# A change to a kernel

A Trainium2 kernel in raw Bass. Each change is traced through the code before it is run; then its result is given, and at the end why.

## The inputs

From the reference program:

~~~python
kernel_name = 'mk_flamingo_gated_d4_seqx_r8_05b618'
~~~

The reference program's inputs, by name, type and shape:

~~~text
x: float32 [8, 128, 128]
ctx_1024: float32 [8, 77, 128]
mask_BxSxS2_ik0: int32 [8, 128, 77]
mask_BxS2_if1: int32 [8, 77]
g_xattn: float32 [4]
g_ffn: float32 [4]
L0_xattn_Wq: float32 [128, 1024]
L0_xattn_Wk: float32 [128, 1024]
L0_xattn_Wv: float32 [128, 1024]
L0_xattn_Wo: float32 [1024, 128]
L0_ffn_w_router: float32 [8, 128]
L0_ffn_w_gate: float32 [256, 128]
L0_ffn_w_down: float32 [8, 128, 256]
L1_xattn_w_kv: float32 [128, 2048]
L1_xattn_w_q: float32 [128, 1024]
L1_xattn_w_out1: float32 [1024, 128]
L1_xattn_w_out2: float32 [128, 128]
L1_xattn_gamma: float32 [128]
L1_ffn_Wg: float32 [128, 8]
L1_ffn_bg: float32 [8]
L1_ffn_W1: float32 [8, 128, 256]
L1_ffn_b1: float32 [8, 256]
L1_ffn_W2: float32 [8, 256, 128]
L1_ffn_b2: float32 [8, 128]
L2_xattn_w_sim: float32 [384]
L2_xattn_b_sim: float32 [1]
L2_xattn_W_qv: float32 [512, 128]
L2_xattn_b_qv: float32 [128]
L2_ffn_gate_w: float32 [8, 128]
L2_ffn_gate_b: float32 [8]
L2_ffn_w1: float32 [8, 128, 512]
L2_ffn_b1: float32 [8, 512]
L2_ffn_w2: float32 [8, 512, 128]
L2_ffn_b2: float32 [8, 128]
L3_xattn_Wq: float32 [128, 128]
L3_xattn_Wk: float32 [128, 128]
L3_xattn_Wv: float32 [128, 128]
L3_xattn_Wo: float32 [128, 128]
L3_ffn_Wr: float32 [128, 8]
L3_ffn_br: float32 [8]
L3_ffn_ln_g: float32 [128]
L3_ffn_ln_b: float32 [128]
L3_ffn_W1: float32 [8, 128, 512]
L3_ffn_b1: float32 [8, 512]
L3_ffn_W2: float32 [8, 512, 128]
L3_ffn_b2: float32 [8, 128]
~~~

## The kernel

This version passes the check below. Parts that the changes do not touch are left out, as marked.

~~~python
from contextlib import ExitStack
import concourse.bass as bass
from concourse import mybir
F32 = mybir.dt.float32
I32 = mybir.dt.int32
ALU = mybir.AluOpType
ACT = mybir.ActivationFunctionType
AX_X = mybir.AxisListType.X
B = 8
S = 128
D = 128
K = 77
H = 16
G = 4
NG = H // G
E = 8
HALF = 4 * S
UNITS = 2 * E
CAPACITY = 160
NEG = -1.0e30
EPS = 1e-5
class Chain:
    def __init__(self, eng, sem):
        self.eng, self.sem, self.base, self.n = eng, sem, 0, 0
    def at(self, base):
        self.base, self.n = base, 0
    def __call__(self, instruction):
        instruction.then_inc(self.sem, 1)
        self.n += 1
        self.eng.wait_ge(self.sem, self.base + self.n)
def positive(value):
    return not isinstance(value, int) or value > 0
class Attention:
    BANK = {"S": (0,), "T": (1,), "A": (2,), "R": (3,), "Z": (3,), "Y": (3,), "F": (4, 5, 6, 7)}
    PROJECTED = BANK["F"]
# ... lines 36 to 41 left out
        def due(kind, n, group, ticks, place):
            tick = group + ticks
            late.setdefault((tick % NG, place), []).append((kind, n, tick // NG))
# ... lines 45 to 66 left out
    def bank(self, slot):
        return None if slot[0] in "XN" else self.BANK[slot[0]][slot[1] % len(self.BANK[slot[0]])]
    def there(self, slot, step):
        return not isinstance(step, int) or 0 <= step - slot[2] < B
    def before(self, bank, step):
        base = self.start[bank] + self.first[bank]
        if isinstance(step, int):
            return base + sum(self.bank(s) == bank and self.there(s, e) for e in range(step) for s in self.slots)
        one = self.before(bank, 1)
        return (step - 1) * self.each[bank] + one
    def use(self, kind, n, b):
        slot = next(s for s in self.slots if s[:2] == (kind, n))
        step, bank = b + slot[2], self.bank(slot)
        if isinstance(step, int) and step < 0:
            return bank, self.start[bank] + sum(self.bank(("F", f)) == bank for f in range(n))
        earlier = [s for s in self.slots[:self.slots.index(slot)] if self.bank(s) == bank and self.there(s, step)]
        return bank, self.before(bank, step) + len(earlier)
    def end(self):
        return [self.before(k, B + 1) for k in range(8)]
PROJECTIONS = {
# ... lines 87 to 90 left out
SPREAD = {0: (3, 3, 2, 2), 1: (2, 1, 1, 2), 3: (1, 0, 0, 1)}
HIDDEN_BLOCKS = {0: 2, 1: 2, 2: 4, 3: 4}
SHARED = 0
def build(nc, A, out):
    ctx = ExitStack()
    with ctx:
        def sb(name, shape, dt=F32):
            return ctx.enter_context(nc.sbuf_tensor(name, shape, dt))
        sems = {}
        def sem(name):
            if name not in sems:
                sems[name] = ctx.enter_context(nc.semaphore(name))
            return sems[name]
        P = [ctx.enter_context(nc.psum_tensor(f"bank{i}", [128, 512], F32)) for i in range(8)]
        x = sb("x", [S, B, D])
        xn = sb("xn", [S, B, D])
        xnT = sb("xnT", [D, B, S])
        cx = sb("cx", [K, B, D])
        cxT = sb("cxT", [D, B, K])
        ident = sb("ident", [128, 128])
        ones = sb("ones", [128, 128])
# ... lines 112 to 114 left out
        exponent = sb("exponent", [128, 8])
# ... lines 116 to 134 left out
        bsim = sb("bsim", [128, 1])
# ... lines 136 to 138 left out
        kM = [sb(f"kM{j}", [128, H, K]) for j in range(2)]
# ... lines 140 to 146 left out
        pT = [sb(f"pT{g}", [K, G, S]) for g in range(NG)]
# ... lines 148 to 157 left out
        NB = {0: 2, 1: 2, 2: 4, 3: 4}
# ... lines 159 to 164 left out
        col = {n: sb(f"c_{n}", [128, B]) for n in ("m1", "m2", "z", "rz", "km", "s")}
        combT = sb("combT", [E, B, S])
        c3 = sc[:, 0:2, :, :].rearrange("p a b k -> p (a b) k")
        c2 = sc[:, 2:4, :, :].rearrange("p a b k -> p (a b) k")
        aT = [sb(f"aT{j}", [K, S]) for j in range(2)]
        fq = qT[1]
        fm = yb
        fc = qT[0]
        sim = pr[:, 0:2, :, :].rearrange("p a b k -> p (a b) k")
        m8 = sb("m8", [S, B])
        nm8 = sb("nm8", [S, B])
        z8 = sb("z8", [S, B])
        mT = sb("mT", [B, S])
        row1 = sb("row1", [B, 4])
        bT = sb("bT", [S, B])
        hc = sb("hc", [D, B])
        filled = [sem(f"filled{i}") for i in range(8)]
        taken = [sem(f"taken{i}") for i in range(8)]
        uses, count, attn, ffn = {}, [0] * 8, {}, {}
        def plan_use(key, bank):
            uses[key] = (bank, count[bank])
            count[bank] += 1
        for b in range(B):
            plan_use(("cx", b), b)
        for n in range(4):
            plan_use(("turn", f"a{n}", 0), 6)
            plan_use(("turn", f"a{n}", 1), 7 if n == 2 else 3)
            if n == 2:
                for b in range(B):
                    plan_use(("sim", b), b % 2)
                    plan_use(("aT", b), 2 + b % 2)
                    plan_use(("hq", b), 4 + b % 2)
                plan_use("mT", 6)
                plan_use("bT", 7)
                plan_use("hc", 6)
# ... lines 200 to 227 left out
        def hidden_use(n, i, q, nb):
            if HIDDEN_BLOCKS[n] == 4:
                return nb, 4 * i + (ffn[n][nb] + q)
            bank = 2 * (q % 2) + nb
            return bank, 2 * i + (ffn[n][bank] + q // 2)
        def out_use(n, i, q):
            after_b2 = isinstance(i, int) and n != SHARED
            return 4 + q % 2, 2 * i + (ffn[n][4 + q % 2] + q // 2 + after_b2)
        def fill(pe, use):
            if positive(use[1]):
                pe.wait_ge(taken[use[0]], use[1])
            return P[use[0]]
        def read(eng, use):
            eng.wait_ge(filled[use[0]], use[1] + 1)
            return P[use[0]]
        def after(eng, use):
            eng.wait_ge(taken[use[0]], use[1] + 1)
        block = ctx.enter_context(nc.Block())
        def bc(ap, shape):
            return ap.to_broadcast(shape)
        loads = {}
        def loaded(eng, group):
            eng.wait_ge(sem("ld_" + group), loads[group])
        def row_of(ap):
            return ap.rearrange("(a n) -> a n", a=1)
        def all_rows(ap, n):
            return row_of(ap).to_broadcast([128, n])
        plan = []
        def want(group, dst, src):
            plan.append((group, dst, src))
            loads[group] = loads.get(group, 0) + 16
        for c_ in range(2):
            want(f"x{c_}", x[:, 4 * c_:4 * c_ + 4, :], A["x"][4 * c_:4 * c_ + 4].rearrange("b t d -> t b d"))
        want("cx", cx[:, :, :], A["ctx_1024"].rearrange("b t d -> t b d"))
        want("gates", gates[:, 0:4], all_rows(A["g_xattn"], 4))
        want("gates", gates[:, 4:8], all_rows(A["g_ffn"], 4))
        want("w0", w["L0v"][:, :], A["L0_xattn_Wv"])
        want("w0", w["L0q"][:, :], A["L0_xattn_Wq"])
        want("w0", w["L0qs"][:, :], A["L0_xattn_Wq_swapped"])
        want("w0", w["L0k"][:, :], A["L0_xattn_Wk"])
        want("w0", w["L0ks"][:, :], A["L0_xattn_Wk_swapped"])
        want("cos", cos[:, :], A["rope_cos"])
        want("cos", sin[:, :], A["rope_sin"])
        want("mask", maskI[:, :, :], A["mask_BxSxS2_ik0"].rearrange("b q k -> q b k"))
# ... lines 272 to 305 left out
        def _(sp):
            for group, dst, src in plan:
                sp.dma_start(dst, src).then_inc(sem("ld_" + group), 16)
            for n in range(4):
                with sp.Fori(1, E // 2) as i:
                    for j in range(2):
                        sp.wait_ge(filled[5], 2 * i + (ffn[n][5] + j - 1))
                        sp.dma_start(we[n][j][:, :], A[f"L{n}_experts"][bass.ds(2 * i + j, 1), :, :].rearrange("a p f -> (a p) f"))\
                          .then_inc(sem(f"ld_e{n}{j}"), 16)
            for c_ in range(2):
                after(sp, out_use(3, E // 2 - 1, 2 * c_ + 1))
                sp.dma_start(out[4 * c_:4 * c_ + 4].rearrange("b t d -> t b d"), x[:, 4 * c_:4 * c_ + 4, :])\
                  .then_inc(sem("stored"), 16)
            sp.wait_ge(sem("stored"), 32)
        def one(tile, b):
            return tile[:, bass.ds(b, 1), :].rearrange("p a n -> p (a n)")
        def own(st):
            return int(st in ("y1", "i3"))
        def norm_begin(v, c, st, lo, hi, src):
            o = own(st)
            for t in range(lo, hi):
                last = v.bn_stats(stats[o][:, t, :], src[:, t, :])
            c(last)
            for t in range(lo, hi):
                last = v.bn_aggr(mv[o][:, t, :], stats[o][:, t, :])
            c(last)
            v.tensor_scalar(ve[o][:, lo:hi], mv[o][:, lo:hi, 1], EPS, None, ALU.add).then_inc(sem(f"var_{st}"), hi - lo)
        rooted = []
        def norm_root(g, st, lo, hi):
            o = own(st)
            if rooted:
                g.wait_ge(*rooted[-1])
            rooted.append((sem(f"rstd_{st}"), hi))
            g.wait_ge(sem(f"var_{st}"), hi)
            g.tensor_tensor(rstd[o][:, lo:hi], ve[o][:, lo:hi], exponent[:, lo:hi], ALU.pow).then_inc(sem(f"rstd_{st}"), hi - lo)
        def norm_end(v, st, lo, hi, src, dst):
            o = own(st)
            v.wait_ge(sem(f"rstd_{st}"), hi)
            for t in range(lo, hi):
                v.tensor_scalar(dst[:, t, :], src[:, t, :], mv[o][:, t, 0:1], rstd[o][:, t:t + 1], ALU.subtract, ALU.mult)\
                 .then_inc(sem(f"out_{st}"), 1)
        def norm_half(v, c, st, c_, src, dst):
            norm_begin(v, c, st, 4 * c_, 4 * c_ + 4, src)
            norm_end(v, st, 4 * c_, 4 * c_ + 4, src, dst)
        def between_stages(n):
            return {1: ("y1", "f1"), 3: ("f3", "i3")}.get(n, (f"f{n}",))
# ... lines 352 to 370 left out
        def between_pool(g, n):
            norms = between_stages(n)
            for k in range(B + len(norms)):
                for stage, st in enumerate(norms):
                    if 0 <= k - stage < B:
                        norm_root(g, st, k - stage, k - stage + 1)
        def turn_tensor(pe, st, c_, src):
            use = uses["turn", st, c_]
            bank = fill(pe, use)
            for t in range(4):
                pe.wait_ge(sem(f"out_{st}"), 4 * c_ + t + 1)
                last = nc.tensor.transpose(bank[:, t * S:(t + 1) * S], src[:, 4 * c_ + t, :], ident[:, :])
            last.then_inc(filled[use[0]], 1)
        def turn_scalar(a, st, c_, dst):
            use = uses["turn", st, c_]
            bank = read(a, use)
            if st == "i3":
                nc.scalar.activation(dst[:, 4 * c_:4 * c_ + 4, :], bank[:, :].rearrange("p (t s) -> p t s", t=4),
                                     ACT.Identity, bias=lng[:, 1:2], scale=lng[:, 0:1]).then_inc(taken[use[0]], 1)
            else:
                nc.scalar.activation(dst[:, 4 * c_:4 * c_ + 4, :], bank[:, :].rearrange("p (t s) -> p t s", t=4),
                                     ACT.Copy).then_inc(taken[use[0]], 1)
        def rounds(eng, m, project, work, begun=lambda: None, extra=lambda step, tick: None):
            def step(s, parity):
                for k, slot in enumerate(m.slots):
                    if k and slot[0] == "S" and isinstance(s, int):
                        extra(s, slot[1] - 1)
                    if m.there(slot, s):
                        kind, n, late = slot
                        if kind == "F":
                            project(s + 1, 1 - parity, n)
                        else:
                            work(kind, n, s - late, (parity + late) % 2)
                if isinstance(s, int):
                    extra(s, NG - 1)
            for f in range(len(m.fills)):
                project(0, 0, f)
            begun()
            for s in (0, 1):
                step(s, s % 2)
            with eng.Fori(1, B // 2 - 1) as i:
                for j in range(2):
                    step(2 * i + j, j)
            for s in range(B - 2, B + 1):
                step(s, s % 2)
        def mha_tensor(pe, n):
            m = attn[n]
            def project(b, j, f):
                kind, part = m.fills[f]
                use = m.use("F", f, b)
                bank = fill(pe, use)
                xb, cxb = one(xnT, b), one(cxT, b)
                if kind == "v":
                    pe.wait_ge(sem(f"cb{n}"), b + 1)
                    width = 512 if m.wide else D
# ... lines 426 to 430 left out
                else:
                    rhs, width = (xb, S) if kind[0] == "q" else (cxb, K)
                    for i in range(4):
                        o = part * 512 + i * 128
                        last = nc.tensor.matmul(bank[:, i * width:(i + 1) * width], w[f"L{n}{kind}"][:, o:o + 128], rhs,
                                                start=True, stop=True)
                last.then_inc(filled[use[0]], 1)
            def projected(pe, b, values):
                for k in m.PROJECTED:
                    last = [f for f, (kind, _) in enumerate(m.fills) if (kind == "v") == values and m.bank(("F", f)) == k]
                    if last:
                        after(pe, m.use("F", last[-1], b))
            def work(kind, g, b, j):
                if kind not in "XN":
# ... lines 445 to 465 left out
                    elif kind == "T":
                        pe.wait_ge(sem(f"weights{n}" if m.wide else f"probs{n}"), NG * b + (g + 1))
                        for i in range(G):
                            last = nc.tensor.transpose(bank[0:K, i * S:(i + 1) * S], pr[:, g, i, :], ident[:, :])
# ... lines 470 to 490 left out
                    else:
# ... lines 492 to 495 left out
                        for i in range(blocks):
                            last = nc.tensor.matmul(bank[:, 0:D], oT[j][:, i, :], w[f"L{n}o"][:, i * D:(i + 1) * D],
                                                    start=i == 0, stop=i == blocks - 1)
                    last.then_inc(filled[use[0]], 1)
            def extra(s, tick):
                if (s, tick) == (1, NG - 1):
                    after(pe, uses["turn", f"a{n}", 1])
            loaded(pe, f"w{n}")
            after(pe, uses["turn", f"a{n}", 0])
            if n == 0:
                for b in range(B):
                    after(pe, uses["cx", b])
            rounds(pe, m, project, work, lambda: turn_tensor(pe, f"a{n}", 1, xn), extra)
        def mha_vector(v, c, n):
            m = attn[n]
            def project(b, j, f):
                kind, part = m.fills[f]
                use = m.use("F", f, b)
                if f == 0:
                    if positive(b):
                        for k in m.PROJECTED:
                            v.wait_ge(filled[k], m.before(k, b - 1))
                    v.tensor_scalar(cb[j][:, :], one(cxT, b), 1.0, None, ALU.mult).then_inc(sem(f"cb{n}"), 1)
                if n == 0 and kind != "v":
                    is_k, is_swapped = kind[0] == "k", kind.endswith("s")
                    pair, width = 2 * part + is_k, K if is_k else S
                    if not is_swapped:
                        done = 6 * b + {0: -2, 1: 0, 2: 1, 3: 3}[pair]
                        if positive(done):
                            v.wait_ge(sem("roped"), done)
                    bank = read(v, use)
                    table = (sin if is_swapped else cos)[:, 0:width].unsqueeze(1).to_broadcast([128, 4, width])
# ... lines 528 to 530 left out
                if n == 1 and kind == "k":
                    bank = read(v, use)
                    for e, done in ((0, sem("k_low")), (1, taken[use[0]])):
                        p_ = slice(64 * e, 64 * e + 64)
                        v.tensor_copy(kM[j][p_, 8 * part + e:8 * part + 8:2, :],
                                      bank[p_, 0:4 * K].rearrange("p (n t) -> p n t", n=4)).then_inc(done, 1)
            def work(kind, g, b, j):
                if kind not in "XN":
                    use = m.use(kind, g, b)
                    if kind == "S":
                        raw = read(v, use)[:, 0:G * K].rearrange("p (h k) -> p h k", h=G)
                        if m.masked:
                            bias = (bias0 if n == 0 else bias3)[:, bass.ds(b, 1), :].to_broadcast([S, G, K])
                            v.tensor_tensor(sc[:, g, :, :], raw, bias, ALU.add).then_inc(taken[use[0]], 1)
                            after(v, use)
                            raw = sc[:, g, :, :]
                        v.tensor_reduce(mx[:, g, :], raw, AX_X, ALU.max).then_inc(sem(f"max{n}"), 1)
                        v.wait_ge(sem(f"max{n}"), NG * b + (g + 1))
                        v.tensor_tensor(sc[:, g, :, :], raw, mx[:, g, :].unsqueeze(2).to_broadcast([S, G, K]), ALU.subtract)\
                         .then_inc(sem("shifted3" if n == 3 else "shifted0") if m.masked else taken[use[0]], 1)
                    if kind == "A" and not m.wide:
                        raw = read(v, use)[:, 0:G * 9].rearrange("p (h d) -> p h d", h=G)
                        v.reciprocal(rc[:, g, :], raw[:, :, 8]).then_inc(sem(f"inverse{n}"), 1)
                        v.wait_ge(sem(f"inverse{n}"), NG * b + (g + 1))
                        v.tensor_tensor(on[:, G * g * 8:G * (g + 1) * 8].rearrange("p (h d) -> p h d", h=G),
# ... lines 556 to 573 left out
            def extra(s, tick):
                if (s, tick) in places:
                    t = places.index((s, tick))
                    after(v, m.use("Y", 0, t))
                    between_vector(v, c, n, t)
# ... lines 579 to 581 left out
        def mha_scalar(a, n):
# ... lines 583 to 604 left out
            def work(kind, g, b, j):
# ... lines 606 to 611 left out
                elif kind != "N":
# ... lines 613 to 624 left out
                    if kind == "R":
                        bank = read(a, use)
                        nc.scalar.activation(oT[j][:, 0, :], bank[:, 0:S], ACT.Copy).then_inc(taken[use[0]], 1)
                    if kind == "Z":
                        bank = read(a, use)
                        nc.scalar.activation(zT[:, :], bank[:, 0:S], ACT.Relu).then_inc(taken[use[0]], 1)
            rounds(a, m, project, work, lambda: turn_scalar(a, f"a{n}", 1, xnT))
        def mha_pool(g_, n):
            m = attn[n]
            def project(b, j, f):
                kind, part = m.fills[f]
                use = m.use("F", f, b)
                if n == 0 and kind.endswith("s"):
                    is_k = kind[0] == "k"
                    pair, width = 2 * part + is_k, K if is_k else S
                    after(g_, m.use("F", f - 1, b))
                    after(g_, use)
                    r = rope[pair % 2]
                    done = 6 * b + (0, 1, 3, 4)[pair]
                    if positive(done):
                        g_.wait_ge(sem("roped"), done)
                    if not is_k:
                        g_.tensor_tensor(qT[j][:, 4 * part:4 * part + 4, :], r[:, 0, :, :], r[:, 1, :, :], ALU.add)\
                          .then_inc(sem("roped"), 1)
                    else:
                        for e in range(2):
                            p_ = slice(64 * e, 64 * e + 64)
                            if e:
                                g_.wait_ge(sem("roped"), done + 1)
                            g_.tensor_tensor(kM[j][p_, 8 * part + e:8 * part + 8:2, :], r[p_, 0, :, 0:K], r[p_, 1, :, 0:K], ALU.add)\
                              .then_inc(sem("roped"), 1)
                if kind == "qk":
                    after(g_, use)
                    g_.tensor_tensor(kM[j][:, :, :], k3[:, :].unsqueeze(1).to_broadcast([128, H, K]),
                                     headmask[:, :].unsqueeze(2).to_broadcast([128, H, K]), ALU.mult)\
                      .then_inc(sem("k_spread"), 1)
            if n != 1:
                rounds(g_, m, project, lambda *slot: None)
                g_.wait_ge(sem("roped") if n == 0 else sem("k_spread"), 6 * B if n == 0 else B)
        def coat_tensor(pe):
            loaded(pe, "w2")
            after(pe, uses["turn", "a2", 0])
            after(pe, uses["turn", "a2", 1])
            pe.wait_ge(sem("c3"), 2)
            for b in range(B):
                bank = fill(pe, uses["sim", b])
                nc.tensor.matmul(bank[:, 0:K], xnT[:, b, :], c3[:, b, :], start=True, stop=False)
                nc.tensor.matmul(bank[:, 0:K], ones[:, :], c2[:, b, :], start=False, stop=True).then_inc(filled[b % 2], 1)
                if b:
                    coat_turn(pe, b - 1)
            coat_turn(pe, B - 1)
            bank = fill(pe, uses["mT"])
            pe.wait_ge(sem("largest"), B)
            nc.tensor.transpose(bank[0:B, 0:S], m8[:, :], ident[:, :]).then_inc(filled[6], 1)
            bank = fill(pe, uses["bT"])
            pe.wait_ge(sem("token_weights"), 1)
            nc.tensor.transpose(bank[:, 0:B], mT[:, :], ident[0:B, 0:B]).then_inc(filled[7], 1)
            bank = fill(pe, uses["hc"])
            after(pe, uses["bT"])
            for b in range(B):
                last = nc.tensor.matmul(bank[:, b:b + 1], xn[:, b, :], bT[:, b:b + 1], start=True, stop=True)
            last.then_inc(filled[6], 1)
            for b in range(B):
                bank = fill(pe, uses["feat", b])
                pe.wait_ge(sem("by_bar"), b + 1)
                for i, feature in enumerate((xnT, fq, fm, fc)):
                    nc.tensor.matmul(bank[:, 0:D], feature[:, b, :], wqv[:, i, :], start=i == 0, stop=False)
                nc.tensor.matmul(bank[:, 0:D], ones[0:1, :], bqv[:, :], start=False, stop=True).then_inc(filled[6 + b % 2], 1)
        def coat_turn(pe, b):
            bank = fill(pe, uses["aT", b])
            pe.wait_ge(sem("a_weights"), b + 1)
            nc.tensor.transpose(bank[0:K, 0:S], sim[:, b, :], ident[:, :]).then_inc(filled[2 + b % 2], 1)
            bank = fill(pe, uses["hq", b])
            after(pe, uses["aT", b])
            nc.tensor.matmul(bank[:, 0:S], cx[:, b, :], aT[b % 2][:, :], start=True, stop=True).then_inc(filled[4 + b % 2], 1)
        def coat_scalar(a):
            for b in range(B):
                a.wait_ge(sem("largest_neg"), b + 1)
                nc.scalar.activation(sim[:, b, :], sim[:, b, :], ACT.Exp, bias=nm8[:, b:b + 1], accum_out=z8[:, b:b + 1])\
                  .then_inc(sem("a_exp"), 1)
                if b:
                    coat_take(a, b - 1)
            coat_take(a, B - 1)
            a.wait_ge(sem("row_max"), 1)
            nc.scalar.activation(mT[:, :], mT[:, :], ACT.Exp, bias=row1[:, 0:1], accum_out=row1[:, 1:2]).then_inc(sem("row_exp"), 1)
        def coat_take(a, b):
            bank = read(a, uses["aT", b])
            nc.scalar.activation(aT[b % 2][:, :], bank[0:K, 0:S], ACT.Copy).then_inc(taken[2 + b % 2], 1)
        def coat_vector(v, c):
            loaded(v, "w2")
            v.tensor_scalar(c3[:, :, :], cxT[:, :, :], wsim[:, 2:3], wsim[:, 0:1], ALU.mult, ALU.add).then_inc(sem("c3"), 1)
            v.tensor_scalar(c2[:, :, :], cxT[:, :, :], wsim[:, 1:2], None, ALU.mult).then_inc(sem("c3"), 1)
            def features(b):
                bank = read(v, uses["hq", b])
                c(v.tensor_copy(fq[:, b, :], bank[:, 0:S]))
                v.tensor_tensor(fm[:, b, :], bank[:, 0:S], xnT[:, b, :], ALU.mult).then_inc(taken[4 + b % 2], 1)
            def weights(b):
                v.wait_ge(sem("a_exp"), b + 1)
                c(v.reciprocal(col["rz"][:, b:b + 1], z8[:, b:b + 1]))
                v.tensor_scalar(sim[:, b, :], sim[:, b, :], col["rz"][:, b:b + 1], None, ALU.mult).then_inc(sem("a_weights"), 1)
            for b in range(B):
                bank = read(v, uses["sim", b])
                v.tensor_scalar(sim[:, b, :], bank[:, 0:K], bsim[:, 0:1], None, ALU.add).then_inc(taken[b % 2], 1)
                after(v, uses["sim", b])
                v.tensor_reduce(m8[:, b:b + 1], sim[:, b, :], AX_X, ALU.max).then_inc(sem("largest"), 1)
                v.wait_ge(sem("largest"), b + 1)
                v.tensor_scalar(nm8[:, b:b + 1], m8[:, b:b + 1], -1.0, None, ALU.mult).then_inc(sem("largest_neg"), 1)
                if b:
                    weights(b - 1)
                if b > 1:
                    features(b - 2)
            weights(B - 1)
            features(B - 2)
            features(B - 1)
            bank = read(v, uses["mT"])
            v.tensor_copy(mT[:, :], bank[0:B, 0:S]).then_inc(taken[6], 1)
            after(v, uses["mT"])
            v.tensor_reduce(row1[:, 0:1], mT[:, :], AX_X, ALU.max, negate=True).then_inc(sem("row_max"), 1)
            v.wait_ge(sem("row_exp"), 1)
            c(v.reciprocal(row1[:, 2:3], row1[:, 1:2]))
            v.tensor_scalar(mT[:, :], mT[:, :], row1[:, 2:3], None, ALU.mult).then_inc(sem("token_weights"), 1)
            bank = read(v, uses["bT"])
            v.tensor_copy(bT[:, :], bank[:, 0:B]).then_inc(taken[7], 1)
            bank = read(v, uses["hc"])
            v.tensor_copy(hc[:, :], bank[:, 0:B]).then_inc(taken[6], 1)
            after(v, uses["hc"])
            for b in range(B):
                v.tensor_scalar(fc[:, b, :], xnT[:, b, :], hc[:, b:b + 1], None, ALU.mult).then_inc(sem("by_bar"), 1)
            for b in range(B):
                bank = read(v, uses["feat", b])
                v.scalar_tensor_tensor(x[:, b, :], bank[:, 0:D], tg[:, 2:3], x[:, b, :], ALU.mult, ALU.add)\
                 .then_inc(taken[6 + b % 2], 1)
                if b:
                    after(v, uses["feat", b - 1])
                    between_vector(v, c, 2, b - 1)
            after(v, uses["feat", B - 1])
            between_vector(v, c, 2, B - 1)
            between_vector(v, c, 2, B)
        def part(i, q):
            return (q % 2, q // 2) if isinstance(i, int) and i else (q // 2, q % 2)
        def ffn_loop(eng, unit, biases=None):
            with eng.Fori(0, E // 2 - 1) as i:
                for q in range(4):
                    unit(i, q)
            if biases:
                biases()
            for q in range(4):
                unit(E // 2 - 1, q)
        def ffn_tensor(pe, n):
# ... lines 774 to 776 left out
            def hidden(i, q):
                j, c_ = part(i, q)
                if n != SHARED and (j, q) in ((0, 0), (1, 1), (1, 2)):
                    pe.wait_ge(sem(f"ld_e{n}{j}"), 16 * i + 16)
                weights = wg if n == SHARED else we[n][j]
                for nb in range(blocks):
                    use = hidden_use(n, i, q, nb)
                    bank = fill(pe, use)
                    nc.tensor.matmul(bank[:, :], weights[:, nb * 128:(nb + 1) * 128], src[:, 4 * c_:4 * c_ + 4, :],
                                     start=True, stop=True).then_inc(filled[use[0]], 1)
            def outputs(i, q):
                j, c_ = part(i, q)
# ... lines 789 to 805 left out
            def unit(i, q):
                if n != SHARED:
                    if q < 3:
                        hidden(i, q + 1)
                    elif not isinstance(i, int):
                        hidden(i + 1, 0)
                outputs(i, q)
# ... lines 813 to 858 left out
            def hidden(i, q):
                for nb in range(blocks):
                    use = hidden_use(n, i, q, nb)
                    bank = read(a, use)
                    if n == SHARED:
                        nc.scalar.activation(hT[q % 2][:, nb, :], bank[:, :], func).then_inc(taken[use[0]], 1)
                    else:
                        at = 2 * 128 * blocks + nb
                        nc.scalar.activation(hT[q % 2][:, nb, :], bank[:, :], func, bias=we[n][part(i, q)[0]][:, at:at + 1])\
                          .then_inc(taken[use[0]], 1)
            def unit(i, q):
                if q < 3:
                    hidden(i, q + 1)
                elif not isinstance(i, int):
                    hidden(i + 1, 0)
# ... lines 874 to 883 left out
                def biases():
                    for c_ in range(2):
                        bank = read(a, uses["combT", n, c_])
                        nc.scalar.activation(combT[:, 4 * c_:4 * c_ + 4, :], bank[0:E, :].rearrange("p (t s) -> p t s", t=4),
                                             ACT.Copy).then_inc(taken[6 + c_], 1)
                ffn_loop(a, unit, biases)
        def ffn_vector(v, c, n):
            s3 = small
            def wide(tile):
                return tile[:, :].unsqueeze(2).to_broadcast([128, B, E])
            def first_largest(values, largest, chosen):
                c(v.tensor_tensor(s3["eq"][:, :, :], values[:, :, :], wide(largest), ALU.is_equal))
                c(v.tensor_tensor(s3["eq"][:, :, :], s3["eq"][:, :, :], s3["pri"][:, :, :], ALU.mult))
                c(v.tensor_reduce(col["km"][:, :], s3["eq"][:, :, :], AX_X, ALU.max))
                c(v.tensor_tensor(chosen[:, :, :], s3["eq"][:, :, :], wide(col["km"]), ALU.is_equal))
# ... lines 899 to 917 left out
            else:
# ... lines 919 to 936 left out
                c(v.tensor_scalar(col["km"][:, :], col["km"][:, :], tg[:, 4 + n:5 + n], None, ALU.mult))
                v.tensor_tensor(s3["cb"][:, :, :], s3["ex"][:, :, :], wide(col["km"]), ALU.mult).then_inc(sem("combined"), 1)
            v.wait_ge(sem("combined"), n + 1)
            def unit(i, q):
# ... lines 941 to 959 left out
            def biases():
                for c_ in range(2):
                    use = uses["b2", n, c_]
                    bank = read(v, use)
                    v.wait_ge(taken[use[0]], use[1])
                    xs = x[:, 4 * c_:4 * c_ + 4, :]
                    v.tensor_tensor(xs, xs, bank[:, :].rearrange("p (t d) -> p t d", t=4), ALU.add).then_inc(taken[4 + c_], 1)
                if n == 2:
                    loaded(v, "w3")
                    c(v.tensor_scalar(bias3[:, :, :], validI[:, :, :], 0, NEG, ALU.is_equal, ALU.mult))
                    c(v.tensor_tensor(bias3[:, :, :], bias3[:, :, :], causal[:, :].unsqueeze(1).to_broadcast([S, B, K]), ALU.min))
            ffn_loop(v, unit, biases if n != SHARED else None)
        @block.gpsimd
        def _(g):
            done = sem("constants")
            g.memset(ident[:, :], 0.0).then_inc(done, 1)
            g.memset(ones[:, :], 1.0).then_inc(done, 1)
            g.memset(upper[:, :], 1.0).then_inc(done, 1)
            g.memset(headmask[:, :], 1.0).then_inc(done, 1)
            g.memset(causal[:, :], 0.0).then_inc(done, 1)
            g.memset(exponent[:, :], -0.5).then_inc(done, 1)
            for j in range(2):
                g.memset(kM[j][:, :, :], 0.0).then_inc(done, 1)
                g.memset(va8[j][:, :, 8:9], 1.0).then_inc(done, 1)
            for e in range(E):
                g.memset(small["pri"][:, :, e:e + 1], float(E - e)).then_inc(done, 1)
            g.wait_ge(done, 10 + E)
            g.affine_select(out=ident[:, :], in_=ident[:, :], compare_op=ALU.not_equal, fill=1.0, base=0,
                            pattern=[[-1, 128]], channel_multiplier=1).then_inc(done, 1)
            g.affine_select(out=upper[:, :], in_=upper[:, :], compare_op=ALU.is_ge, fill=0.0, base=0,
                            pattern=[[1, 128]], channel_multiplier=-1).then_inc(done, 1)
            g.affine_select(out=causal[:, :], in_=causal[:, :], compare_op=ALU.is_ge, fill=NEG, base=0,
                            pattern=[[-1, K]], channel_multiplier=1).then_inc(done, 1)
            g.affine_select(out=headmask[:, :], in_=headmask[:, :], compare_op=ALU.is_ge, fill=0.0, base=0,
                            pattern=[[-8, H]], channel_multiplier=1).then_inc(done, 1)
            g.wait_ge(done, 14 + E)
            g.affine_select(out=headmask[:, :], in_=headmask[:, :], compare_op=ALU.is_ge, fill=0.0, base=7,
                            pattern=[[8, H]], channel_multiplier=-1).then_inc(done, 1)
            g.wait_ge(done, 15 + E)
            for n in range(4):
                for c_ in range(2):
                    norm_root(g, f"a{n}", 4 * c_, 4 * c_ + 4)
                if n != 2:
                    mha_pool(g, n)
                between_pool(g, n)
        CONSTANTS = 15 + E
        @block.tensor
        def _(pe):
            pe.wait_ge(sem("constants"), CONSTANTS)
            loaded(pe, "cx")
            for b in range(B):
                bank = fill(pe, uses["cx", b])
                nc.tensor.transpose(bank[:, 0:K], cx[:, b, :], ident[0:K, 0:K]).then_inc(filled[b], 1)
            for n in range(4):
                turn_tensor(pe, f"a{n}", 0, xn)
                if n == 2:
                    turn_tensor(pe, "a2", 1, xn)
                    coat_tensor(pe)
                else:
                    mha_tensor(pe, n)
                ffn_tensor(pe, n)
        @block.scalar
        def _(a):
            loaded(a, "gates")
            nc.scalar.activation(tg[:, :], gates[:, :], ACT.Tanh).then_inc(sem("tg"), 1)
            for b in range(B):
                bank = read(a, uses["cx", b])
                nc.scalar.activation(cxT[:, b, :], bank[:, 0:K], ACT.Copy).then_inc(taken[b], 1)
            a.wait_ge(sem("constants"), CONSTANTS)
            for n in range(4):
                turn_scalar(a, f"a{n}", 0, xnT)
                if n == 2:
                    turn_scalar(a, "a2", 1, xnT)
                    coat_scalar(a)
                else:
                    mha_scalar(a, n)
                for c_ in range(2):
                    turn_scalar(a, f"f{n}", c_, xnT)
                ffn_scalar(a, n)
        @block.vector
        def _(v):
            c = Chain(v, sem("vector"))
            for c_ in range(2):
                loaded(v, f"x{c_}")
                norm_half(v, c, "a0", c_, x, xn)
            v.wait_ge(sem("constants"), CONSTANTS)
            v.wait_ge(sem("tg"), 1)
            loaded(v, "mask")
            loaded(v, "cos")
            c(v.tensor_scalar(bias0[:, :, :], maskI[:, :, :], 0, NEG, ALU.is_equal, ALU.mult))
            for b in range(B):
                after(v, uses["cx", b])
            for n in range(4):
                if n == 1:
                    loaded(v, "w1")
                if n == 2:
                    coat_vector(v, c)
                else:
                    mha_vector(v, c, n)
                ffn_vector(v, c, n)
def kernel(**inputs):
# ... lines 1061 to 1075 left out
    def rows(a):
        e, r, m = a.shape
        return a.reshape(e, r // 128, 128, m).transpose(0, 2, 1, 3).reshape(e, 128, -1)
# ... lines 1079 to 1087 left out
    arrays["rope_cos"], arrays["rope_sin"] = (_np.tile(a, (2, 1)).astype(_np.float32) for a in one_head)
    nc = _bacc.Bacc("TRN2", target_bir_lowering=False, num_devices=1)
    aps, feed = {}, {}
    for n, a in arrays.items():
        a = _np.ascontiguousarray(a)
        feed[f"in_{n}"] = a
        aps[n] = nc.dram_tensor(f"in_{n}", a.shape, mybir.dt.from_np(a.dtype), kind="ExternalInput").ap()
    out = nc.dram_tensor("out_0", (B, S, D), F32, kind="ExternalOutput").ap()
# ... lines 1096 to 1099 left out
~~~

## The check

Each version is built for the chip and then run in the instruction-level simulator with its race detector on. The run must end, and the outputs must be finite and agree with the reference within bounds. A version can fail by a data race, a semaphore race, a deadlock, NaN or inf, wrong values, a read of memory that it has not written, or a refusal by the build. The simulator fills memory that was never written with NaN and refuses most reads of bytes that still belong to an earlier tile.

## Change 1, to the kernel above

~~~diff
--- before.py
+++ after.py
@@ -166,14 +166,14 @@
         combT = sb("combT", [E, B, S])
         c3 = sc[:, 0:2, :, :].rearrange("p a b k -> p (a b) k")
         c2 = sc[:, 2:4, :, :].rearrange("p a b k -> p (a b) k")
-        aT = [sb(f"aT{j}", [K, S]) for j in range(2)]
+        aT = pT
         fq = qT[1]
         fm = yb
         fc = qT[0]
         sim = pr[:, 0:2, :, :].rearrange("p a b k -> p (a b) k")
         m8 = sb("m8", [S, B])
-        nm8 = sb("nm8", [S, B])
         z8 = sb("z8", [S, B])
+        rz8 = sb("rz8", [S, B])
         mT = sb("mT", [B, S])
         row1 = sb("row1", [B, 4])
         bT = sb("bT", [S, B])
@@ -190,10 +190,10 @@
             plan_use(("turn", f"a{n}", 0), 6)
             plan_use(("turn", f"a{n}", 1), 7 if n == 2 else 3)
             if n == 2:
-                for b in range(B):
-                    plan_use(("sim", b), b % 2)
-                    plan_use(("aT", b), 2 + b % 2)
-                    plan_use(("hq", b), 4 + b % 2)
+                for c_ in range(2):
+                    plan_use(("sim", c_), c_)
+                    plan_use(("aT", c_), 2 + c_)
+                    plan_use(("hq", c_), 4 + c_)
                 plan_use("mT", 6)
                 plan_use("bT", 7)
                 plan_use("hc", 6)
@@ -261,11 +261,11 @@
         want("cx", cx[:, :, :], A["ctx_1024"].rearrange("b t d -> t b d"))
         want("gates", gates[:, 0:4], all_rows(A["g_xattn"], 4))
         want("gates", gates[:, 4:8], all_rows(A["g_ffn"], 4))
-        want("w0", w["L0v"][:, :], A["L0_xattn_Wv"])
-        want("w0", w["L0q"][:, :], A["L0_xattn_Wq"])
-        want("w0", w["L0qs"][:, :], A["L0_xattn_Wq_swapped"])
-        want("w0", w["L0k"][:, :], A["L0_xattn_Wk"])
-        want("w0", w["L0ks"][:, :], A["L0_xattn_Wk_swapped"])
+        want("w0q", w["L0q"][:, :], A["L0_xattn_Wq"])
+        want("w0qs", w["L0qs"][:, :], A["L0_xattn_Wq_swapped"])
+        want("w0k", w["L0k"][:, :], A["L0_xattn_Wk"])
+        want("w0ks", w["L0ks"][:, :], A["L0_xattn_Wk_swapped"])
+        want("w0v", w["L0v"][:, :], A["L0_xattn_Wv"])
         want("cos", cos[:, :], A["rope_cos"])
         want("cos", sin[:, :], A["rope_sin"])
         want("mask", maskI[:, :, :], A["mask_BxSxS2_ik0"].rearrange("b q k -> q b k"))
@@ -419,6 +419,8 @@
                 kind, part = m.fills[f]
                 use = m.use("F", f, b)
                 bank = fill(pe, use)
+                if n == 0 and isinstance(b, int) and b == 0:
+                    loaded(pe, f"w0{kind}")
                 xb, cxb = one(xnT, b), one(cxT, b)
                 if kind == "v":
                     pe.wait_ge(sem(f"cb{n}"), b + 1)
@@ -500,7 +502,8 @@
             def extra(s, tick):
                 if (s, tick) == (1, NG - 1):
                     after(pe, uses["turn", f"a{n}", 1])
-            loaded(pe, f"w{n}")
+            if n:
+                loaded(pe, f"w{n}")
             after(pe, uses["turn", f"a{n}", 0])
             if n == 0:
                 for b in range(B):
@@ -661,21 +664,37 @@
             if n != 1:
                 rounds(g_, m, project, lambda *slot: None)
                 g_.wait_ge(sem("roped") if n == 0 else sem("k_spread"), 6 * B if n == 0 else B)
+        SIM = 4 * K
         def coat_tensor(pe):
+            def turn_weights(c_):
+                bank = fill(pe, uses["aT", c_])
+                pe.wait_ge(sem("a_weights"), c_ + 1)
+                for i in range(4):
+                    last = nc.tensor.transpose(bank[0:K, i * S:(i + 1) * S], sim[:, 4 * c_ + i, :], ident[:, :])
+                last.then_inc(filled[2 + c_], 1)
+            def attend(c_):
+                bank = fill(pe, uses["hq", c_])
+                after(pe, uses["aT", c_])
+                for i in range(4):
+                    last = nc.tensor.matmul(bank[:, i * S:(i + 1) * S], cx[:, 4 * c_ + i, :], aT[c_][:, i, :], start=True, stop=True)
+                last.then_inc(filled[4 + c_], 1)
             loaded(pe, "w2")
-            after(pe, uses["turn", "a2", 0])
-            after(pe, uses["turn", "a2", 1])
             pe.wait_ge(sem("c3"), 2)
-            for b in range(B):
-                bank = fill(pe, uses["sim", b])
-                nc.tensor.matmul(bank[:, 0:K], xnT[:, b, :], c3[:, b, :], start=True, stop=False)
-                nc.tensor.matmul(bank[:, 0:K], ones[:, :], c2[:, b, :], start=False, stop=True).then_inc(filled[b % 2], 1)
-                if b:
-                    coat_turn(pe, b - 1)
-            coat_turn(pe, B - 1)
+            for c_ in range(2):
+                bank = fill(pe, uses["sim", c_])
+                after(pe, uses["turn", "a2", c_])
+                for i in range(4):
+                    b, block = 4 * c_ + i, bank[:, i * K:(i + 1) * K]
+                    nc.tensor.matmul(block, xnT[:, b, :], c3[:, b, :], start=True, stop=False)
+                    last = nc.tensor.matmul(block, ones[:, :], c2[:, b, :], start=False, stop=True)
+                last.then_inc(filled[c_], 1)
+            turn_weights(0)
             bank = fill(pe, uses["mT"])
-            pe.wait_ge(sem("largest"), B)
+            pe.wait_ge(sem("largest"), 2)
             nc.tensor.transpose(bank[0:B, 0:S], m8[:, :], ident[:, :]).then_inc(filled[6], 1)
+            attend(0)
+            turn_weights(1)
+            attend(1)
             bank = fill(pe, uses["bT"])
             pe.wait_ge(sem("token_weights"), 1)
             nc.tensor.transpose(bank[:, 0:B], mT[:, :], ident[0:B, 0:B]).then_inc(filled[7], 1)
@@ -686,63 +705,69 @@
             last.then_inc(filled[6], 1)
             for b in range(B):
                 bank = fill(pe, uses["feat", b])
+                pe.wait_ge(sem("attended"), b // 4 + 1)
+                after(pe, uses["hq", b // 4])
                 pe.wait_ge(sem("by_bar"), b + 1)
                 for i, feature in enumerate((xnT, fq, fm, fc)):
                     nc.tensor.matmul(bank[:, 0:D], feature[:, b, :], wqv[:, i, :], start=i == 0, stop=False)
                 nc.tensor.matmul(bank[:, 0:D], ones[0:1, :], bqv[:, :], start=False, stop=True).then_inc(filled[6 + b % 2], 1)
-        def coat_turn(pe, b):
-            bank = fill(pe, uses["aT", b])
-            pe.wait_ge(sem("a_weights"), b + 1)
-            nc.tensor.transpose(bank[0:K, 0:S], sim[:, b, :], ident[:, :]).then_inc(filled[2 + b % 2], 1)
-            bank = fill(pe, uses["hq", b])
-            after(pe, uses["aT", b])
-            nc.tensor.matmul(bank[:, 0:S], cx[:, b, :], aT[b % 2][:, :], start=True, stop=True).then_inc(filled[4 + b % 2], 1)
         def coat_scalar(a):
-            for b in range(B):
-                a.wait_ge(sem("largest_neg"), b + 1)
-                nc.scalar.activation(sim[:, b, :], sim[:, b, :], ACT.Exp, bias=nm8[:, b:b + 1], accum_out=z8[:, b:b + 1])\
-                  .then_inc(sem("a_exp"), 1)
-                if b:
-                    coat_take(a, b - 1)
-            coat_take(a, B - 1)
+            def take(c_):
+                bank = read(a, uses["aT", c_])
+                nc.scalar.activation(aT[c_][:, :, :], bank[0:K, :].rearrange("p (b t) -> p b t", b=4), ACT.Copy)\
+                  .then_inc(taken[2 + c_], 1)
+            def attended(c_):
+                bank = read(a, uses["hq", c_])
+                nc.scalar.activation(fq[:, 4 * c_:4 * c_ + 4, :], bank[:, :].rearrange("p (b t) -> p b t", b=4), ACT.Copy)\
+                  .then_inc(sem("attended"), 1)
+            for c_ in range(2):
+                a.wait_ge(sem("a_shifted"), c_ + 1)
+                half = sim[:, 4 * c_:4 * c_ + 4, :]
+                nc.scalar.activation(half, half, ACT.Exp).then_inc(sem("a_exp"), 1)
+            take(0)
             a.wait_ge(sem("row_max"), 1)
             nc.scalar.activation(mT[:, :], mT[:, :], ACT.Exp, bias=row1[:, 0:1], accum_out=row1[:, 1:2]).then_inc(sem("row_exp"), 1)
-        def coat_take(a, b):
-            bank = read(a, uses["aT", b])
-            nc.scalar.activation(aT[b % 2][:, :], bank[0:K, 0:S], ACT.Copy).then_inc(taken[2 + b % 2], 1)
+            take(1)
+            attended(0)
+            attended(1)
         def coat_vector(v, c):
             loaded(v, "w2")
             v.tensor_scalar(c3[:, :, :], cxT[:, :, :], wsim[:, 2:3], wsim[:, 0:1], ALU.mult, ALU.add).then_inc(sem("c3"), 1)
             v.tensor_scalar(c2[:, :, :], cxT[:, :, :], wsim[:, 1:2], None, ALU.mult).then_inc(sem("c3"), 1)
-            def features(b):
-                bank = read(v, uses["hq", b])
-                c(v.tensor_copy(fq[:, b, :], bank[:, 0:S]))
-                v.tensor_tensor(fm[:, b, :], bank[:, 0:S], xnT[:, b, :], ALU.mult).then_inc(taken[4 + b % 2], 1)
-            def weights(b):
-                v.wait_ge(sem("a_exp"), b + 1)
-                c(v.reciprocal(col["rz"][:, b:b + 1], z8[:, b:b + 1]))
-                v.tensor_scalar(sim[:, b, :], sim[:, b, :], col["rz"][:, b:b + 1], None, ALU.mult).then_inc(sem("a_weights"), 1)
-            for b in range(B):
-                bank = read(v, uses["sim", b])
-                v.tensor_scalar(sim[:, b, :], bank[:, 0:K], bsim[:, 0:1], None, ALU.add).then_inc(taken[b % 2], 1)
-                after(v, uses["sim", b])
-                v.tensor_reduce(m8[:, b:b + 1], sim[:, b, :], AX_X, ALU.max).then_inc(sem("largest"), 1)
-                v.wait_ge(sem("largest"), b + 1)
-                v.tensor_scalar(nm8[:, b:b + 1], m8[:, b:b + 1], -1.0, None, ALU.mult).then_inc(sem("largest_neg"), 1)
-                if b:
-                    weights(b - 1)
-                if b > 1:
-                    features(b - 2)
-            weights(B - 1)
-            features(B - 2)
-            features(B - 1)
+            def shift(c_):
+                use, half, largest = uses["sim", c_], sim[:, 4 * c_:4 * c_ + 4, :], m8[:, 4 * c_:4 * c_ + 4]
+                bank = read(v, use)
+                v.tensor_scalar(half, bank[:, 0:SIM].rearrange("p (b k) -> p b k", b=4), bsim[:, 0:1], None, ALU.add)\
+                 .then_inc(taken[c_], 1)
+                after(v, use)
+                v.tensor_reduce(largest, half, AX_X, ALU.max).then_inc(sem("largest"), 1)
+                v.wait_ge(sem("largest"), c_ + 1)
+                v.tensor_tensor(half, half, largest.unsqueeze(2).to_broadcast([S, 4, K]), ALU.subtract).then_inc(sem("a_shifted"), 1)
+            def weights(c_):
+                half = sim[:, 4 * c_:4 * c_ + 4, :]
+                v.wait_ge(sem("a_exp"), c_ + 1)
+                c(v.tensor_reduce(z8[:, 4 * c_:4 * c_ + 4], half, AX_X, ALU.add))
+                c(v.reciprocal(rz8[:, 4 * c_:4 * c_ + 4], z8[:, 4 * c_:4 * c_ + 4]))
+                v.tensor_tensor(half, half, rz8[:, 4 * c_:4 * c_ + 4].unsqueeze(2).to_broadcast([S, 4, K]), ALU.mult)\
+                 .then_inc(sem("a_weights"), 1)
+            def by_token(c_):
+                use = uses["hq", c_]
+                bank = read(v, use)
+                v.tensor_tensor(fm[:, 4 * c_:4 * c_ + 4, :], bank[:, :].rearrange("p (b t) -> p b t", b=4),
+                                xnT[:, 4 * c_:4 * c_ + 4, :], ALU.mult).then_inc(taken[use[0]], 1)
+            shift(0)
+            shift(1)
+            weights(0)
             bank = read(v, uses["mT"])
             v.tensor_copy(mT[:, :], bank[0:B, 0:S]).then_inc(taken[6], 1)
             after(v, uses["mT"])
             v.tensor_reduce(row1[:, 0:1], mT[:, :], AX_X, ALU.max, negate=True).then_inc(sem("row_max"), 1)
+            weights(1)
             v.wait_ge(sem("row_exp"), 1)
             c(v.reciprocal(row1[:, 2:3], row1[:, 1:2]))
             v.tensor_scalar(mT[:, :], mT[:, :], row1[:, 2:3], None, ALU.mult).then_inc(sem("token_weights"), 1)
+            by_token(0)
+            by_token(1)
             bank = read(v, uses["bT"])
             v.tensor_copy(bT[:, :], bank[:, 0:B]).then_inc(taken[7], 1)
             bank = read(v, uses["hc"])
@@ -972,46 +997,54 @@
         @block.gpsimd
         def _(g):
             done = sem("constants")
-            g.memset(ident[:, :], 0.0).then_inc(done, 1)
+            g.memset(ident[:, :], 0.0).then_inc(sem("identity"), 1)
+            g.memset(exponent[:, :], -0.5).then_inc(sem("identity"), 1)
+            g.wait_ge(sem("identity"), 2)
+            g.affine_select(out=ident[:, :], in_=ident[:, :], compare_op=ALU.not_equal, fill=1.0, base=0,
+                            pattern=[[-1, 128]], channel_multiplier=1).then_inc(sem("identity"), 1)
+            g.wait_ge(sem("identity"), 3)
+            for c_ in range(2):
+                norm_root(g, "a0", 4 * c_, 4 * c_ + 4)
+            g.wait_ge(*rooted[-1])
+            for j in range(2):
+                g.memset(kM[j][:, :, :], 0.0).then_inc(done, 1)
             g.memset(ones[:, :], 1.0).then_inc(done, 1)
             g.memset(upper[:, :], 1.0).then_inc(done, 1)
             g.memset(headmask[:, :], 1.0).then_inc(done, 1)
             g.memset(causal[:, :], 0.0).then_inc(done, 1)
-            g.memset(exponent[:, :], -0.5).then_inc(done, 1)
             for j in range(2):
-                g.memset(kM[j][:, :, :], 0.0).then_inc(done, 1)
                 g.memset(va8[j][:, :, 8:9], 1.0).then_inc(done, 1)
             for e in range(E):
                 g.memset(small["pri"][:, :, e:e + 1], float(E - e)).then_inc(done, 1)
-            g.wait_ge(done, 10 + E)
-            g.affine_select(out=ident[:, :], in_=ident[:, :], compare_op=ALU.not_equal, fill=1.0, base=0,
-                            pattern=[[-1, 128]], channel_multiplier=1).then_inc(done, 1)
+            g.wait_ge(done, 8 + E)
             g.affine_select(out=upper[:, :], in_=upper[:, :], compare_op=ALU.is_ge, fill=0.0, base=0,
                             pattern=[[1, 128]], channel_multiplier=-1).then_inc(done, 1)
             g.affine_select(out=causal[:, :], in_=causal[:, :], compare_op=ALU.is_ge, fill=NEG, base=0,
                             pattern=[[-1, K]], channel_multiplier=1).then_inc(done, 1)
             g.affine_select(out=headmask[:, :], in_=headmask[:, :], compare_op=ALU.is_ge, fill=0.0, base=0,
                             pattern=[[-8, H]], channel_multiplier=1).then_inc(done, 1)
-            g.wait_ge(done, 14 + E)
+            g.wait_ge(done, 11 + E)
             g.affine_select(out=headmask[:, :], in_=headmask[:, :], compare_op=ALU.is_ge, fill=0.0, base=7,
                             pattern=[[8, H]], channel_multiplier=-1).then_inc(done, 1)
-            g.wait_ge(done, 15 + E)
+            g.wait_ge(done, 12 + E)
             for n in range(4):
-                for c_ in range(2):
+                for c_ in range(2 if n else 0):
                     norm_root(g, f"a{n}", 4 * c_, 4 * c_ + 4)
                 if n != 2:
                     mha_pool(g, n)
                 between_pool(g, n)
-        CONSTANTS = 15 + E
+        CONSTANTS = 12 + E
         @block.tensor
         def _(pe):
-            pe.wait_ge(sem("constants"), CONSTANTS)
+            pe.wait_ge(sem("identity"), 3)
             loaded(pe, "cx")
             for b in range(B):
                 bank = fill(pe, uses["cx", b])
                 nc.tensor.transpose(bank[:, 0:K], cx[:, b, :], ident[0:K, 0:K]).then_inc(filled[b], 1)
             for n in range(4):
                 turn_tensor(pe, f"a{n}", 0, xn)
+                if n == 0:
+                    pe.wait_ge(sem("constants"), CONSTANTS)
                 if n == 2:
                     turn_tensor(pe, "a2", 1, xn)
                     coat_tensor(pe)
@@ -1025,7 +1058,6 @@
             for b in range(B):
                 bank = read(a, uses["cx", b])
                 nc.scalar.activation(cxT[:, b, :], bank[:, 0:K], ACT.Copy).then_inc(taken[b], 1)
-            a.wait_ge(sem("constants"), CONSTANTS)
             for n in range(4):
                 turn_scalar(a, f"a{n}", 0, xnT)
                 if n == 2:
~~~

### Trace

1. The hunks in order.
- Aliases: `aT = pT` replaces two [K, S] tiles. `nm8` goes and `rz8` [S, B] comes.
- Plan: `sim`, `aT`, `hq` have two uses each, on banks 0/1, 2/3, 4/5.
- Loads: group `w0` splits into `w0q`, `w0qs`, `w0k`, `w0ks`, `w0v`.
- `project` on the tensor queue waits for `w0{kind}` at b == 0. `loaded(pe, f"w{n}")` applies only for n > 0.
- Layer 2 on tensor, scalar and vector is rewritten in halves of four batches. New semaphores are `a_shifted` and `attended`; `largest_neg` goes.
- Pool constants: semaphore `identity` reaches 3, and the constants total becomes 12 + E. The a0 roots move ahead of most memsets.
- Tensor waits for `identity`, and for the constants after turn a0/0. Scalar loses its constants wait.

2. Alias shapes. `pT[g]` is [K, G, S] = [77, 4, 128]. `take(c_)` writes `aT[c_][:, :, :]` from `bank[0:K, :]` seen as (4, 128), and `attend` reads `aT[c_][:, i, :]`. Could layer 1 still be reading `pT`? `take` starts with `read(a, uses["aT", c_])`, whose increment comes from a transpose issued after all layer 1 matmuls. The Trainium skill states that matmuls complete in program order, so the old reads are over. Layer 3 writes follow later tensor fills in the same way. SBUF use shrinks.

3. Bank counts. Layer 2 adds one use to each of banks 0 to 5. Printed increments: `filled[c_]` and `taken[c_]` for sim, `filled[2 + c_]` and `taken[2 + c_]` for aT, `filled[4 + c_]` and `taken[use[0]]` for hq. That is one each per planned use. Bank 6 still has turn, mT, hc, feat; bank 7 has turn, bT, feat. Later starts come from `count`; the lines that copy it into `ffn` and `attn` are left out. `ffn[n][5]` in the DMA loop reads that same table.

4. Weight waits. `rounds` calls `project(0, 0, f)` for every fill before the loop, so each layer 0 kind waits on its own semaphore at 16 before its first matmul. Step s = 0 already calls project with b = 1, later on the same queue. Kinds named by the code are q, qs, k, ks, v, each with a group. Where `L0o` is loaded, and whether anything else is in `w0`, is left out; no printed line puts it there.

5. Pool counts. `identity` gets two memsets, a wait for 2, then the select, giving 3. `done` gets 2 (kM) + 4 (ones, upper, headmask, causal) + 2 (va8) + E = 8 + E, which matches the first wait. Three selects give 11 + E, and the second headmask select gives 12 + E, which equals CONSTANTS. The three first selects touch different buffers, and headmask's second one waits. `exponent` is covered by `identity` 2 before the first root. The first root waits for `var_a0` at 4, which vector raises after loading x0 with no constants wait. The second waits `rstd_a0` 4 and `var_a0` 8. The layer loop skips them with `range(2 if n else 0)`, so there is no duplicate increment.

6. Does scalar now touch constants early? Its first work is the Tanh from `gates`, which a DMA loads, into `tg`, then `cxT` and turn a0/0, the last two from PSUM. Its layer 0 projection reads come after tensor fills, which tensor issues after `pe.wait_ge(sem("constants"), CONSTANTS)`. Turn a0/1 is also filled after that. Any write of `va8` values from a bank is therefore ordered behind the memset of column 8. The ident transposes wait for `identity` 3. Vector keeps its own constants wait.

7. Similarity banks. For c_ = 0, blocks are columns 0–76, 77–153, 154–230, 231–307, and 308 fp32 fit one 512-column bank. Block i runs `start=True` then `start=False`. Does block 1's start spoil block 0? The Trainium skill's PSUM page says a first matmul clears bits over the bank, not data; block 0 has finished its pair by then. Block 1's second matmul finds its own bits set. The hq blocks and aT transposes are single operations that fill columns 0–511 and accumulate nothing.
`xnT` half c_ is covered by `after(pe, uses["turn", "a2", c_])`, and `c3`, `c2` by `c3` reaching 2.

8. Softmax. `shift(0)` writes sim 0–3, waits its `taken`, reduces to `m8[:, 0:4]`, waits `largest` 1, subtracts, and raises `a_shifted`. `shift(1)` uses 4–7 and values 2. Scalar applies Exp in place after `a_shifted`. `weights(c_)` waits `a_exp`, sums to `z8`, reciprocates to `rz8` and multiplies, with each dependent step chained through `c`. The values equal exp(s − max)/sum as before, and `m8` still holds the true maximum for mT. All `z8`, `rz8` columns are written before they are read. Whether left-out code hard-codes chain positions is not visible; the chain itself counts `self.n`.

9. Deadlock by hand. Tensor: sim0, sim1, aT0 (needs weights(0)), mT (`largest` 2), hq0 (take(0)), aT1 (weights(1)), hq1 (take(1)), bT, hc, feat. Vector: shift0, shift1, weights0 (Exp 0), mT copy, row max, weights1 (Exp 1), wait row_exp, token weights, by_token 0 and 1, bT, hc. Scalar: Exp 0, Exp 1, take0, row Exp, take1, attended 0 and 1. Row Exp needs only the row max, which precedes weights1. take1 needs aT1, which needs weights1, not row_exp. by_token(1) needs hq1, which needs take1. Every wait points at an earlier item, so no cycle closes.

10. Features. fq is written by scalar, fm by vector, fc by vector. Feat b waits `attended` b//4 + 1, `after(pe, uses["hq", b // 4])` and `by_bar` b + 1. For b = 3 that is 1, for b = 4 it is 2, for b = 7 it is 2 and 8. Could the FFN overwrite bank 4 while scalar still reads it, since only vector raises `taken[4]`? The `attended` wait in front of feat puts scalar's read before every later tensor write.

11. Does anything order `attended(c_)` against `by_token(c_)`? Both wait only for `filled[4 + c_]`. For c_ = 0 scalar is held behind take(1); for c_ = 1 both may start when hq1 completes. Both only read bank 5 and write different SBUF tiles, fq and fm. There is no data conflict, as no bytes change. The Trainium skill does warn that ScalarE and VectorE reads of one bank and quadrant at once raise a collision on silicon. The hazard stands there; whether the simulator's detector counts a pair of reads is not shown. This remains the one open place.

12. Operands. Each vector operation has at most one PSUM input: by_token pairs PSUM with `xnT`. PSUM accesses are fp32. Pool touches only SBUF. The broadcasts `unsqueeze(2).to_broadcast([S, 4, K])` match `half`. Nothing here invites a refusal.

13. Weighing. Counts, waits, aliases and arithmetic close. The riskiest new access is scalar's read of the hq banks outside `taken`, closed against later writes by `pe.wait_ge(sem("attended"), b // 4 + 1)`. The unordered read pair on bank 5 is the strongest reason for failure, as a bank conflict, but it changes no data. The forecast is a pass, with that reservation.

Verdict before the run: it passes the check (chance of passing: 70 in 100).

### Result

The version failed with a data race.

~~~text
PsumBankConflict: PSUM bank conflict (core 0): Activation READ(bank4) and the earlier DVE READ(bank4) both use PSUM bank 4, partitions 0-31, and nothing orders them: the earlier instruction is DVE instruction #863 and engine Activation is only synchronized with DVE instructions through #860.
Prior Instruction I-6919 : DVE TensorTensor wait:S[filled4]>=59 out=[dt.float32@yb_set:[[1024, 128], [1, 512]]] in=[dt.float32@bank4_set:[[512, 128], [1, 512]], dt.float32@xnT_set:[[1024, 128], [1, 512]]] op=AluOpType.mult  update:S[taken4]++1
Current Instruction I-4703 : ACT Activation wait:S[filled4]>=59 out=[dt.float32@qT1_set:[[1024, 128], [1, 512]]] in=[dt.float32@bank4_set:[[512, 128], [1, 512]], 0, 1, 0] func=ActivationFunctionType.Copy  update:S[attended]++1
~~~

## Trying a fix

Step 11 found the missing order; the run shows it on bank 4, c_ = 0. DVE #863 (`by_token`) and Activation (`attended`) both wait only for `filled4` >= 59; Activation knows DVE through #860. Vector must wait for `attended`, for both halves, so that `taken` again follows both reads.

~~~diff
--- before.py
+++ after.py
@@ -753,4 +753,5 @@
             def by_token(c_):
                 use = uses["hq", c_]
+                v.wait_ge(sem("attended"), c_ + 1)
                 bank = read(v, use)
                 v.tensor_tensor(fm[:, 4 * c_:4 * c_ + 4, :], bank[:, :].rearrange("p (b t) -> p b t", b=4),
~~~

The vector read of bank 4 or 5 now starts after the scalar read of the same bank has completed. No increment or buffer is added, so counts and space stay. `attended(1)` needs `take(1)`, whose inputs come from `weights(1)`, and the row Exp needs only the row max; vector has issued both before `by_token`, so no cycle closes. What remains is a fault in layer 2 or later that this stop hid, perhaps in left-out lines. Chance of passing: 86 in 100.

The patched version passed the check.

The pass confirms that ordering the two reads clears the reported conflict and that the new wait closes no cycle; the patched version was not run on a chip. The patch cures the fault: scalar's read completes before vector's, and `taken` follows both. It gives up the chance of both reads of one half running together, and it also holds `by_token(0)` behind `take(1)`, which comes before `attended(0)` on scalar's queue. The same line covers bank 5, whose pair no run reported or tested alone.

## Why change 1 failed

The rule that decides the case is on the Trainium skill's PSUM page: accesses of two different engines to one bank × quadrant at the same time collide, reads against reads included.

A chip would be harmed if the reads overlap: the skill page measured ScalarE-read with VectorE-read raising `PSUM_COLLISION` (status 1004) with mostly wrong data in the colliding reads. The kernel before the change had only vector read the hq banks, in `features`, with two operations on one engine. No chip run of this kernel is shown.

The trace in hindsight. Step 11 found the pair and dropped it: "There is no data conflict, as no bytes change." It cited the read-read collision, then left open whether the detector counts a pair of reads. The result shows that it does, and the skill page already called such a pair an error. The quoted reason is false as well: bytes that stay the same in the bank do not protect the readers, since colliding reads can return wrong data. Step 13 repeated that reason in "it changes no data", said that the waits close, and turned the open place into a pass.

Step 11 also took c_ = 0 for the safer half. It says scalar is "held behind take(1)", but that orders nothing against vector's `by_token(0)`. `take(1)` depends on `weights(1)`, which vector issues before `by_token(0)`, so scalar learns only of the earlier work. The run reported the c_ = 0 pair. The printed lines leave bank 5 exposed in the same way, though the message does not name it.

Step 10 covered later tensor writes only, which was sound but not the question. The printed `read` calls on `uses["hq", c_]` in both queues, with no wait between them, showed the fault. Step 12's "at most one PSUM input" holds but does not bear on it.

To carry over. When a change lets a second engine read or write a PSUM bank in a quadrant that another engine also accesses, look for an order between the two accesses; a shared wait on the fill gives none, and reading only is no excuse.
